# A change to a kernel

A Trainium2 kernel in raw Bass. Each change is traced through the code before it is run; then its result is given, and at the end why.

## The inputs

From the reference program:

~~~python
kernel_name = 'mk_adaln_ffn_d2_seqx_r8_4b042a'
~~~

The reference program's inputs, by name, type and shape:

~~~text
x: float32 [64, 32, 512]
itok_B_0_7: int32 [64]
itok_B_2182_4065: int32 [64]
itok_B_8_3872: int32 [64]
_lenS: int32 [64]
L0_cond_W_sess: float32 [8, 32, 64]
L0_cond_b_sess: float32 [8, 64]
L0_cond_W2: float32 [64, 32]
L0_cond_b2: float32 [32]
L0_ffn_W_base: float32 [512, 512]
L0_ffn_b_base: float32 [512]
L0_ffn_W_router: float32 [8, 512]
L0_ffn_A: float32 [8, 16, 512]
L0_ffn_B: float32 [8, 512, 16]
L1_cond_log_dt: float32 [32]
L1_cond_C: float32 [32, 64, 2]
L1_cond_log_A_real: float32 [32, 64]
L1_cond_A_imag: float32 [32, 64]
L1_cond_D: float32 [32]
L1_ffn_up: float32 [16, 32, 128]
L1_ffn_down: float32 [16, 128, 32]
L1_ffn_perm: int32 [512]
~~~

## The kernel

This version passes the check below. Parts that the changes do not touch are left out, as marked.

~~~python
from contextlib import ExitStack
import concourse.bass as bass
from concourse import mybir
P = 128
ALU = mybir.AluOpType
ACT = mybir.ActivationFunctionType
F32 = mybir.dt.float32
F16 = mybir.dt.float16
BF16 = mybir.dt.bfloat16
I32 = mybir.dt.int32
AX_X = mybir.AxisListType.X
ROUND = 1.5 * 2.0 ** 23
LOG2E = 1.4426950408889634
LN2_HI, LN2_LO = 0.693359375, -2.12194440e-4
EXP_COEFFS = [1 / 5040, 1 / 720, 1 / 120, 1 / 24, 1 / 6, 1 / 2, 1.0]
TWO_PI_PARTS = (6.28125, 1.9340515136718750e-3, 1.2556660176e-6)
HALF_PI = 1.5707963267948966
PI_BELOW = 3.1415925
BIG = 3.0e38
def adaln_ffn_kernel(nc, x, x_steps, sess_id, sess_chan_by4, seq_len, conv_len, w_sess, b_sess, w2, b2, w_base_t, b_base_c,
                     low_router_t, lora_b_t, log_dt, c_ri, log_a_re, a_im, d_skip, up, down, perm_c, perm_h, out):
    B, C, T = x.shape
    NS, _, HID = w_sess.shape
    NE = low_router_t.shape[1] - P
    RANK = P // NE
    NST = a_im.shape[1]
    NH, DH, M = up.shape
    KC = T // P
    NT = B * C // T
    TOK = T
    BPG = P // C
    NG = B // BPG
    GPT = NG // NT
    BPT = B // NT
    PAIRS = BPT // 2
    LR = P + NE
    CPQ = C // 4
    NA = 2
    CPA = C // NA
    TOKA = CPA * B
    HQ = NH // 4
    KLEN = T + P
    NI, NJ = 16, 32
    NL = NJ + 2 * NI
    k_rev = nc.dram_tensor("k_rev", [C, 2, KLEN], F16, kind="Internal")
    y_rows = [nc.dram_tensor(f"y_rows{a}", [2 * T, TOKA], F16, kind="Internal") for a in range(NA)]
    out_rows = out.rearrange("a t g h b -> (a t) (g h b)")
    with ExitStack() as ctx:
        def sb(name, shape, dt=F32):
            return ctx.enter_context(nc.sbuf_tensor(name, shape, dt))
        def sem(name):
            return ctx.enter_context(nc.semaphore(name))
# ... lines 53 to 64 left out
        ramp = sb("ramp", [P, NE])
        sc_w = sb("sc_w", [P, 2 * NG], I32)
        row_w = sb("row_w", [P, NG], I32)
        cmask = sb("cmask", [P, NG])
        quad_iota = sb("quad_iota", [P, BPG])
        quad_hot = sb("quad_hot", [P, BPG])
        cmask4 = sb("cmask4", [P, NG, BPG])
        w_raw = sb("w_raw", [P, NG, HID])
        w_bd = sb("w_bd", [P, NG // 2, BPG, HID])
        sid_e = sb("sid_e", [NS, B], I32)
        onehot_e = sb("onehot_e", [NS, 2, B // 2])
# ... lines 76 to 97 left out
        orow_sb = sb("orow_sb", [P, NA, HQ], I32)
        x_sb = sb("x_sb", [P, NG, T])
        hid0 = sb("hid0", [P, 8, T])
        c0 = hid0[:, 4:8, :]
# ... lines 102 to 147 left out
        def toep(h, part):
            if h < C // 4:
                t = toep_0[:, h]
            elif h < C // 2:
                t = (ph, turns)[h // 4 - 2].rearrange("p h l -> p (h l)").bitcast(F16)
                t = t.rearrange("p (n two l) -> p n two l", two=2, l=T)[:, h % 4]
            else:
                t = x_sb[:, h - C // 2, :].bitcast(F16).rearrange("p (two l) -> p two l", two=2)
            return t if part is None else t[:, part, :] if part == 0 else t[:, part, :].bitcast(BF16)
        y32 = w_raw[:, :, :].rearrange("p n h -> p (n h)").rearrange("p (n c k b) -> p n c k b", n=2, c=2, k=KC)
        def y_part(quarter, part):
            if quarter % 2 == 1:
                return c0_lo[:, part].bitcast(F16)
            t = w_bd[:, :, :, :].rearrange("p n b h -> p (n b h)").bitcast(F16)
            return t.rearrange("p (two k n) -> p two k n", two=2, k=KC)[:, part]
        def y_pair(n, part):
            j = n % (CPQ // 2)
            return y_part(n // (CPQ // 2), part)[:, :, 2 * B * j:2 * B * (j + 1)].rearrange("p k (c b) -> p c k b", c=2)
        def stacked(a, h):
            if a == 0:
                return toep(h, None).rearrange("p two l -> p (two l)")
            t = (w_bd[:, :, :, :].rearrange("p n b h -> p (n b h)"), None, tables[:, 0:2048], tables[:, 2048:4096])[h // 4]
            if h // 4 == 1:
                t = (wb_hi, wb_lo)[h % 4 // 2].rearrange("p k t -> p (k t)").bitcast(F16)
                return t[:, TOKA * (h % 2):TOKA * (h % 2 + 1)]
            return t.bitcast(F16)[:, TOKA * (h % 4):TOKA * (h % 4 + 1)]
        hid1 = hid0
        ot = u[:, :, :, :, :].rearrange("p a k h b -> p (a k h b)").rearrange("p (n t) -> p n t", t=TOKA)
        bank = [ctx.enter_context(nc.psum_tensor(f"bank{i}", [P, 512], F32)) for i in range(8)]
# ... lines 177 to 186 left out
        s_b2 = sem("s_b2")
        s_ct = sem("s_ct")
        s_tu = sem("s_tu")
        s_k4p = sem("s_k4p")
        s_bs = sem("s_bs")
        s_w2 = sem("s_w2")
        s_x = [sem(f"s_x{i}") for i in range(NG)]
        s_wb = sem("s_wb")
        s_ar = sem("s_ar")
# ... lines 196 to 203 left out
        s_row = sem("s_row")
        s_wg = [sem(f"s_wg{i}") for i in range(NG)]
        s_wbd = sem("s_wbd")
        s_ohe = sem("s_ohe")
# ... lines 208 to 259 left out
        def ring(n):
            return ps_f[unit[n] % 2]
        def wait_filled(eng, n):
            eng.wait_ge(s_fd[unit[n] % 2], unit[n] // 2 + 1)
        def wait_freed(eng, n):
            eng.wait_ge(s_ff[unit[n] % 2], unit[n] // 2 + 1)
        def wait_free(eng, n):
            if unit[n] >= 2:
                eng.wait_ge(s_ff[unit[n] % 2], unit[n] // 2)
        def filled(ins, n):
            ins.then_inc(s_fd[unit[n] % 2], 1)
        def freed(ins, n):
            ins.then_inc(s_ff[unit[n] % 2], 1)
# ... lines 273 to 282 left out
        def _(sp):
            sp.dma_start(sc_w[:, :], bass.AP(tensor=sess_chan_by4.tensor, offset=0, ap=[[2 * NG, BPG], [0, C], [1, 2 * NG]])
                         ).then_inc(s_idx, 16)
            xg = x.rearrange("(g b) c t -> g (b c) t", b=BPG)
# ... lines 287 to 304 left out
            def load_steps(g):
                if g >= 2:
                    sp.wait_ge(s_res[g - 2], 32)
                    sp.wait_ge(s_ul, KC * (g - 1))
                sp.dma_start(u[:, g % 2].rearrange("p k h b -> p k (h b)"),
                             x_steps[g].rearrange("(k p) h b -> p k (h b)", p=P)).then_inc(s_xt[g], 16)
            def store_result(g):
                for i in (KC - 2, KC - 1):
                    wait_freed(sp, f"oc{g}{i}")
                for a in range(NA):
                    sp.dma_start(out[a, :, g].rearrange("(k p) h b -> p k (h b)", p=P),
                                 u[:, g % 2, :, CPA * a:CPA * (a + 1), :].rearrange("p k h b -> p k (h b)")).then_inc(s_res[g], 16)
# ... lines 317 to 319 left out
            load_steps(1)
            for i in range(3 * GPT, NG):
                sp.dma_start(x_sb[:, i, :], xg[i]).then_inc(s_x[i], 16)
            for r in range(4):
# ... lines 324 to 334 left out
            def load_toeplitz(g):
                for h in range(CPQ * g, CPQ * (g + 1)):
                    src = bass.AP(tensor=k_rev, offset=2 * h * KLEN, ap=[[1, P], [KLEN, 2], [1, T]])
                    sp.dma_start(toep(h, None), src).then_inc(s_tp[h // 4], 16)
            def store_rows(g):
                sp.wait_ge(s_ye, (g + 1) * CPQ // 2)
                for part in range(2):
                    sp.dma_start(y_rows[g // 2][T * part:T * (part + 1), TOK * (g % 2):TOK * (g % 2 + 1)].rearrange(
                        "(k p) n -> p k n", p=P), y_part(g, part)).then_inc(s_ys[g], 16)
# ... lines 344 to 347 left out
            store_result(2)
            sp.wait_ge(s_hd, 2 * NG)
            load_toeplitz(2)
            load_toeplitz(3)
# ... lines 352 to 355 left out
        def _(pool):
# ... lines 357 to 378 left out
            def session_weights(i):
                nc.gpsimd.indirect_dma_start(
                    out=w_raw[:, i, :], out_offset=None, in_=w_sess.rearrange("e c h -> (e c) h"),
                    in_offset=bass.IndirectOffsetOnAxis(ap=row_w[:, i:i + 1], axis=0)).then_inc(s_wg[i], 16)
            for i in range(NG):
                session_weights(i)
            def stack_up():
                pool.wait_ge(s_up, 1)
                nc.gpsimd.tensor_tensor(up_st[:, :, :], up_t, up_st[:, :, :], ALU.subtract).then_inc(s_up, 1)
            pool_chain = [0]
            def then(ins):
                pool_chain[0] += 1
                ins.then_inc(s_pch, 1)
                pool.wait_ge(s_pch, pool_chain[0])
            def kernel_gain():
                G = nc.gpsimd
# ... lines 395 to 417 left out
            def cond_lo(n):
                g, i = n // GPT, n % GPT
                pool.wait_ge(s_ch, n + 1)
                nc.gpsimd.tensor_tensor(c0_lo[:, g % 2, :, P * i:P * (i + 1)], c0[:, n % 4, :].rearrange("p (k n) -> p k n", k=KC),
                                        c0_hi[:, g % 2, :, P * i:P * (i + 1)], ALU.subtract).then_inc(s_cl, 1)
            def result_lo(g, i):
                pool.wait_ge(s_uf, KC * g + i + 1)
                b = slice(BPT * g, BPT * (g + 1))
                nc.gpsimd.tensor_tensor(u_lo[:, i, :, b], u[:, g % 2, i], u_hi[:, i, :, b], ALU.subtract).then_inc(s_ul, 1)
# ... lines 427 to 432 left out
                    kernel_gain()
                if g == 1:
                    pool.wait_ge(s_kf, 1)
                    nc.gpsimd.tensor_tensor(decay, k4t[:, 0, :].unsqueeze(2).broadcast_to([P, C, NJ + NI]),
                                            lgrid[:, 0:NJ + NI].unsqueeze(1).broadcast_to([P, C, NJ + NI]), ALU.mult).then_inc(s_kd0, 1)
                if g >= 1:
                    for i in range(KC):
                        result_lo(g - 1, i)
                if g == 2:
                    stack_up()
            for i in range(KC):
                result_lo(NT - 1, i)
            pool.wait_ge(s_yrow, 1)
            for a in range(NA):
                for q in range(2):
                    pool.wait_ge(s_ys[2 * a + q], 32)
                for j in range(NH // 2):
                    nc.gpsimd.indirect_dma_start(
                        out=stacked(a, 2 * j), out_offset=None, in_=y_rows[a][:, :],
                        in_offset=bass.IndirectOffsetOnAxis(ap=yrow_sb[:, j:j + 1], axis=0)).then_inc(s_yg[NH // 2 * a + j], 16)
            for g in range(NT):
                pool.wait_ge(s_res[g], 32)
            for n in range(NA * HQ):
                pool.wait_ge(s_oe, 2 * (n + 1))
                nc.gpsimd.indirect_dma_start(
                    out=out_rows, out_offset=bass.IndirectOffsetOnAxis(ap=orow_sb[:, n // HQ, n % HQ:n % HQ + 1], axis=0),
                    in_=ot[:, n % 4, :], in_offset=None, compute_op=ALU.add).then_inc(s_add[n % 4], 16)
            for i in range(4):
                pool.wait_ge(s_add[i], 16 * NA * HQ // 4)
        @block.scalar
        def _(act):
            act.dma_start(sid_e[:, :], sess_even_odd.broadcast_to([NS, B])).then_inc(s_bs, 16)
            act.dma_start(bs_sb[:, :], b_sess).then_inc(s_bs, 16)
            act.dma_start(b2_col[:, :], bass.AP(tensor=b2.tensor, offset=0, ap=[[0, BPG], [1, C], [1, 1]])).then_inc(s_b2, 16)
            act.wait_ge(s_z0, 1)
            for i in range(2):
                act.dma_start(w2_bd[HID * i:HID * (i + 1), C * i:C * (i + 1)], w2).then_inc(s_w2, 16)
            def cond_bias(n):
                if n == 0:
                    act.wait_ge(s_b2, 16)
                act.wait_ge(s_hu, n + 1)
                if n >= 2:
                    act.wait_ge(s_tu, n - 1)
                nc.scalar.activation(c_t[:, n % 2, :], ps_g[:, :], ACT.Identity, bias=b2_col[:, 0:1]).then_inc(s_ct, 1)
            def gelus(g):
                for n in range(GPT * g, GPT * (g + 1)):
                    for m in (2 * n, 2 * n + 1):
                        act.wait_ge(s_hd, m + 1)
                        if m >= 4:
                            act.wait_ge(s_hu, m // 2 - 1)
                        nc.scalar.activation(hid0[:, m % 4, :], ps_h[m % 3][:, :], ACT.Gelu,
                                             bias=bias_h[:, m:m + 1]).then_inc(s_hg, 1)
                    if n > GPT * g:
                        cond_bias(n - 1)
                cond_bias(n)
            act.wait_ge(s_ff[unit["bias"] % 2], 1)
            def cond_hi(n):
                g, i = n // GPT, n % GPT
                act.wait_ge(s_cv, n + 1)
                if g >= 2 and i == 0:
                    wait_filled(act, f"oc{g - 2}{KC - 1}")
                nc.scalar.copy(c0_hi[:, g % 2, :, P * i:P * (i + 1)],
                               c0[:, n % 4, :].rearrange("p (k n) -> p k n", k=KC)).then_inc(s_ch, 1)
            gelus(0)
            act.wait_ge(s_ar, 16)
            nc.scalar.copy(ar_hi[:, :, :], ar_t).then_inc(s_wh, 1)
            for n in range(GPT):
                cond_hi(n)
            act.wait_ge(s_wb, 32)
            nc.scalar.copy(wb_hi[:, :, :], wb_t).then_inc(s_wh, 1)
            nc.scalar.copy(b_hi[:, :], b_t).then_inc(s_wh, 1)
            act.wait_ge(s_ka, 1)
            nc.scalar.activation(ksin[:, 0, :], ks[:, 5, 0:NST], ACT.Sin)
            nc.scalar.activation(ksin[:, 1, :], ks[:, 5, 0:NST], ACT.Sin, scale=0.5).then_inc(s_kb, 1)
            for g in range(NT):
                if g + 1 < NT:
                    gelus(g + 1)
                    for n in range(GPT * (g + 1), GPT * (g + 2)):
                        cond_hi(n)
                wait_filled(act, f"hw{g}")
                if g >= 1:
                    wait_filled(act, f"oc{g - 1}{KC - 1}")
                nc.scalar.copy(hwt_hi[:, :], ring(f"hw{g}")[:, :]).then_inc(s_hwt, 1)
                if g == 0:
                    act.wait_ge(s_kf, 1)
                    for cols, bias in ((slice(0, NJ), offs[:, 0:1]), (slice(NJ, NJ + NI), halves[:, 2:3]),
                                       (slice(NJ + NI, NL), halves[:, 0:1])):
                        last = nc.scalar.activation(turns[:, :, cols], ph[:, :, cols], ACT.Identity, bias=bias, scale=1.0 / (4 * HALF_PI))
                    last.then_inc(s_kt0, 1)
                if g == 1:
                    act.wait_ge(s_ka, 2)
                    act.wait_ge(s_kd0, 1)
                    for cols, bias in ((slice(0, NJ), offs[:, 1:2]), (slice(NJ, NJ + NI), halves[:, 2:3]),
                                       (slice(NJ + NI, NL), halves[:, 1:2])):
                        nc.scalar.activation(turns[:, :, cols], ph[:, :, cols], ACT.Sin, bias=bias)
                    nc.scalar.activation(decay, decay, ACT.Exp).then_inc(s_kb, 1)
                    act.wait_ge(s_upd, 64)
                    act.wait_ge(s_idn, 4)
                    nc.scalar.activation(up_st[:, :, :], up_t, ACT.Identity, scale=low_half[:, 0:1]).then_inc(s_up, 1)
                for i in range(KC):
                    wait_freed(act, f"oc{g}{i}")
                    nc.scalar.copy(u_hi[:, i, :, BPT * g:BPT * (g + 1)], u[:, g % 2, i]).then_inc(s_uf, 1)
            for n in range(C // 2):
                quarter, j = n // (CPQ // 2), n % (CPQ // 2)
                if quarter >= 2 and j == 0:
                    act.wait_ge(s_ys[quarter - 2], 32)
                act.wait_ge(s_yf, n + 1)
                nc.scalar.copy(y_pair(n, 0), y32[:, n % 2]).then_inc(s_yh, 1)
            for n in range(4 * NH):
                act.wait_ge(s_ud, n + 1)
                if n >= 8:
                    act.wait_ge(s_od, n // 4 - 1)
                nc.scalar.activation(hid1[:, n % 8, :], ps_u[n % 6][:, :], ACT.Gelu).then_inc(s_ug, 1)
        @block.vector
        def _(dve):
            V = nc.vector
            chain = [0]
            def link(ins):
                chain[0] += 1
                ins.then_inc(s_dch, 1)
                dve.wait_ge(s_dch, chain[0])
            dve.wait_ge(s_cst, 1)
            link(V.tensor_scalar(chan_int[:, :], p_int[:, :], C - 1, None, ALU.bitwise_and))
            link(V.tensor_scalar(par_int[:, :], p_int[:, :], 5, 1, ALU.logical_shift_right, ALU.bitwise_and))
            link(V.tensor_copy(chan_of_p[:, :], chan_int[:, :]))
            link(V.tensor_copy(parity[:, 1:2], par_int[:, :]))
            dve.wait_ge(s_idx, 16)
            V.tensor_scalar(row_w[:, :], sc_w[:, 0:NG], float(C), chan_of_p[:, 0:1], ALU.mult, ALU.add).then_inc(s_row, 1)
            link(V.tensor_scalar(lo_rows[:, :], parity[:, 1:2], float(T), None, ALU.mult))
            link(V.tensor_scalar(quad_int[:, :], p_int[:, :], 5, None, ALU.logical_shift_right))
            link(V.tensor_copy(quad_of_p[:, :], quad_int[:, :]))
            link(V.tensor_scalar(quad_hot[:, :], quad_iota[:, :], quad_of_p[:, 0:1], None, ALU.is_equal))
            link(V.tensor_scalar(cmask[:, :], sc_w[:, NG:2 * NG], chan_of_p[:, 0:1], None, ALU.is_gt))
            link(V.tensor_tensor(cmask4[:, :, :], cmask[:, :].unsqueeze(2).broadcast_to([P, NG, BPG]),
                                 quad_hot[:, :].unsqueeze(1).broadcast_to([P, NG, BPG]), ALU.mult))
            dve.wait_ge(s_bs, 32)
            V.tensor_scalar(onehot_e[:, :, :], sid_e[:, :].rearrange("e (b two) -> e two b", two=2), p_col[0:NS, 0:1], None,
                            ALU.is_equal).then_inc(s_ohe, 1)
            def exp_small(dst_p, dst_scale, z, tmp_k, tmp_r):
                link(V.tensor_scalar(tmp_k, z, LOG2E, ROUND, ALU.mult, ALU.add))
                link(V.tensor_scalar(tmp_k, tmp_k, ROUND, -126.0, ALU.subtract, ALU.max))
                link(V.scalar_tensor_tensor(tmp_r, tmp_k, -LN2_HI, z, ALU.mult, ALU.add))
                link(V.scalar_tensor_tensor(tmp_r, tmp_k, -LN2_LO, tmp_r, ALU.mult, ALU.add))
                V.tensor_scalar(dst_scale, tmp_k, 127.0, 2.0 ** 23, ALU.add, ALU.mult)
                link(V.tensor_scalar(dst_p, tmp_r, EXP_COEFFS[0], None, ALU.mult))
                for c in EXP_COEFFS[1:]:
                    link(V.scalar_tensor_tensor(dst_p, dst_p, c, tmp_r, ALU.add, ALU.mult))
            N1 = NST + 1
            def kernel_phases():
                dve.wait_ge(s_kin, 64)
                exp_small(ks[:, 2, 0:N1], ksc[:, 0:N1], kz[:, :], ks[:, 0, 0:N1], ks[:, 1, 0:N1])
                link(V.scalar_tensor_tensor(ke[:, :], ks[:, 2, 0:N1], 1.0, ksc[:, 0:N1].bitcast(F32), ALU.add, ALU.mult))
                dt = ke[:, NST:N1]
                link(V.tensor_scalar(re, ke[:, 0:NST], dt, -1.0, ALU.mult, ALU.mult))
                link(V.tensor_scalar(im, kai[:, :], dt, None, ALU.mult))
                link(V.tensor_scalar(ks[:, 4, 0:NST], im, 1.0 / (4 * HALF_PI), ROUND, ALU.mult, ALU.add))
                link(V.tensor_scalar(ks[:, 4, 0:NST], ks[:, 4, 0:NST], ROUND, None, ALU.subtract))
                src = im
                for part in TWO_PI_PARTS:
                    link(V.scalar_tensor_tensor(ks[:, 5, 0:NST], ks[:, 4, 0:NST], -part, src, ALU.mult, ALU.add))
                    src = ks[:, 5, 0:NST]
                V.tensor_scalar(ks[:, 5, 0:NST], src, -PI_BELOW, PI_BELOW, ALU.max, ALU.min).then_inc(s_ka, 1)
            def kernel_exp():
                link(V.tensor_scalar(kz[:, 0:NST], re, -87.0, None, ALU.max))
                exp_small(ks[:, 2, 0:NST], ksc[:, 0:NST], kz[:, 0:NST], ks[:, 0, 0:NST], ks[:, 1, 0:NST])
                scale = ksc[:, 0:NST].bitcast(F32)
                link(V.tensor_scalar(ks[:, 3, 0:NST], scale, 1.0, None, ALU.subtract))
                link(V.tensor_tensor(em1, ks[:, 2, 0:NST], scale, ALU.mult))
                link(V.tensor_tensor(em1, em1, ks[:, 3, 0:NST], ALU.add))
                link(V.tensor_scalar(ex, em1, 1.0, None, ALU.add))
                V.tensor_scalar(exm2, ex, -2.0, None, ALU.mult)
                V.tensor_copy(k4[:, 0, 1, :], re)
                V.tensor_copy(k4[:, 1, 1, :], im)
                link(V.tensor_scalar(ar, ke[:, 0:NST], -1.0, None, ALU.mult))
                link(V.tensor_tensor(inv, ar, ar, ALU.mult))
                link(V.tensor_tensor(t1, ai, ai, ALU.mult))
                link(V.tensor_tensor(inv, inv, t1, ALU.add))
                link(V.tensor_scalar(inv, inv, 0.5, None, ALU.mult))
                V.reciprocal(inv, inv).then_inc(s_ke, 1)
            def weights(n):
                dve.wait_ge(s_wg[n], 16)
                if n >= NG // 2:
                    dve.wait_ge(s_hd, 2 * (n - NG // 2 + 1))
                V.tensor_tensor(w_bd[:, n % (NG // 2), :, :], w_raw[:, n, :].unsqueeze(1).broadcast_to([P, BPG, HID]),
                                cmask4[:, n, :].unsqueeze(2).broadcast_to([P, BPG, HID]), ALU.mult).then_inc(s_wbd, 1)
            wait_filled(dve, "bias")
            ins = V.tensor_copy(bias_h[:, :], ring("bias")[:, 0:B // 2])
            freed(ins, "bias")
            def cond_out(n):
                g, i = n // GPT, n % GPT
                dve.wait_ge(s_tu, n + 1)
                if n >= 4:
                    dve.wait_ge(s_cl, n - 3)
                m = tmask[:, :, BPG * n:BPG * (n + 1)].unsqueeze(3).broadcast_to([P, KC, BPG, C])
                V.tensor_tensor(c0[:, n % 4, :].rearrange("p (k b s) -> p k b s", k=KC, s=C),
                                ps_c[n % 2][:, :].rearrange("p (k b s) -> p k b s", k=KC, s=C), m, ALU.mult).then_inc(s_cv, 1)
            def turned_lo(g):
                dve.wait_ge(s_hwt, g + 1)
                ins = V.tensor_tensor(hwt_lo[:, :], ring(f"hw{g}")[:, :], hwt_hi[:, :], ALU.subtract)
                freed(ins, f"hw{g}")
            def low_rank(g, i):
                return ps_h[i] if g == NT - 1 else ring(f"lr{g}{i}")
            def wide(a):
                return a.unsqueeze(2).broadcast_to([P, GPT, NE])
            ramps = ramp[:, :].unsqueeze(1).broadcast_to([P, GPT, NE])
            def top(logits, m, first, hot):
                link(V.tensor_reduce(rs[:, m, :], logits, AX_X, ALU.max))
                link(V.tensor_tensor(rt[:, 0], logits, wide(rs[:, m, :]), ALU.is_equal))
                link(V.tensor_tensor(rt[:, 0], rt[:, 0], ramps, ALU.mult))
                link(V.tensor_reduce(rs[:, first, :], rt[:, 0], AX_X, ALU.max))
                link(V.tensor_tensor(rt[:, hot], ramps, wide(rs[:, first, :]), ALU.is_equal))
            def route_top(g):
                for i in range(2):
                    if g == NT - 1:
                        dve.wait_ge(s_lr3, i + 1)
                    else:
                        wait_filled(dve, f"lr{g}{i}")
                    link(V.tensor_copy(lg[:, 2 * i:2 * i + 2, :],
                                       low_rank(g, i)[:, 0:2 * LR].rearrange("p (s n) -> p s n", n=LR)[:, :, P:LR]))
                top(lg[:, :, :], 0, 4, 1)
                link(V.scalar_tensor_tensor(rt[:, 2], rt[:, 1], -BIG, lg[:, :, :], ALU.mult, ALU.add))
                top(rt[:, 2], 1, 5, 3)
            def route_exp(g):
                link(V.tensor_tensor(rs[:, 2, :], rs[:, 1, :], rs[:, 0, :], ALU.subtract))
                link(V.tensor_scalar(rs[:, 2, :], rs[:, 2, :], -87.0, None, ALU.max))
                exp_small(re_[:, 2, :], re_i[:, :], rs[:, 2, :], re_[:, 0, :], re_[:, 1, :])
                link(V.scalar_tensor_tensor(rs[:, 3, :], re_[:, 2, :], 1.0, re_i[:, :].bitcast(F32), ALU.add, ALU.mult))
            def route_weights(g):
                link(V.tensor_scalar(rs[:, 6, :], rs[:, 3, :], 0.5, 0.5, ALU.mult, ALU.add))
                link(V.reciprocal(rs[:, 6, :], rs[:, 6, :]))
                link(V.tensor_tensor(rs[:, 7, :], rs[:, 6, :], rs[:, 3, :], ALU.mult))
                link(V.tensor_tensor(rt[:, 1], rt[:, 1], wide(rs[:, 6, :]), ALU.mult))
                link(V.tensor_tensor(rt[:, 3], rt[:, 3], wide(rs[:, 7, :]), ALU.mult))
                link(V.tensor_tensor(rt[:, 4], rt[:, 1], rt[:, 3], ALU.add))
                if g >= 1:
                    wait_filled(dve, f"hw{g - 1}")
                for i in range(2):
                    ins = V.tensor_tensor(
                        hw[:, 2 * i:2 * i + 2, :].rearrange("p s (e r) -> p s e r", e=NE),
                        low_rank(g, i)[:, 0:2 * LR].rearrange("p (s n) -> p s n", n=LR)[:, :, 0:P].rearrange("p s (e r) -> p s e r", e=NE),
                        rt[:, 4, 2 * i:2 * i + 2, :].unsqueeze(3).broadcast_to([P, 2, NE, RANK]), ALU.mult)
                    if g == NT - 1:
                        ins.then_inc(s_hw3, 1)
                    else:
                        freed(ins, f"lr{g}{i}")
            def kernel_tables():
                dve.wait_ge(s_k4p, 1)
                link(V.tensor_copy(k4t[:, :, :], ps_g[:, 0:4 * C].rearrange("p (a h) -> p a h", a=4)))
                V.tensor_tensor(ph[:, :, :], k4t[:, 1, :].unsqueeze(2).broadcast_to([P, C, NL]),
                                lgrid[:, :].unsqueeze(1).broadcast_to([P, C, NL]), ALU.mult).then_inc(s_kf, 1)
            def kernel_turns():
                dve.wait_ge(s_kt0, 1)
                link(V.tensor_scalar(turns[:, :, :], turns[:, :, :], ROUND, ROUND, ALU.add, ALU.subtract))
            def kernel_reduced(i):
                link(V.scalar_tensor_tensor(ph[:, :, :], turns[:, :, :], -TWO_PI_PARTS[i], ph[:, :, :], ALU.mult, ALU.add))
            def kernel_bounds():
                for cols, lo, hi in regions:
                    last = V.tensor_scalar(ph[:, :, cols], ph[:, :, cols], lo, hi, ALU.max, ALU.min)
                last.then_inc(s_ka, 1)
            def kernel_factors():
                dve.wait_ge(s_kb, 2)
                sines = turns
                link(V.tensor_tensor(coarse, sines[:, :, NJ + NI:NL],
                                     k4t[:, 2, :].unsqueeze(2).broadcast_to([P, C, NI]), ALU.mult))
                link(V.tensor_tensor(coarse2, sines[:, :, NJ:NJ + NI],
                                     k4t[:, 3, :].unsqueeze(2).broadcast_to([P, C, NI]), ALU.mult))
                link(V.tensor_tensor(coarse, coarse, coarse2, ALU.add))
                link(V.tensor_tensor(coarse, coarse, decay[:, :, NJ:NJ + NI], ALU.mult))
                V.tensor_tensor(fine, sines[:, :, 0:NJ], decay[:, :, 0:NJ], ALU.mult).then_inc(s_kt, 1)
            def kernel_out():
                dve.wait_ge(s_dbc, 16)
                link(V.tensor_scalar(last_p[:, :], p_col[0:NI, :], float(NI - 1), None, ALU.is_equal))
                link(V.tensor_scalar(d_bc[:, :], d_bc[:, :], last_p[:, 0:1], None, ALU.mult))
                HALF = C // 2
                for i in range(2):
                    dve.wait_ge(s_kd, i + 1)
                    link(V.tensor_copy(k_sb[:, HALF * i:HALF * (i + 1), :],
                                       ps_c[i][0:NI, :].rearrange("p (h j) -> p h j", j=NJ)))
                link(V.tensor_tensor(k_sb[:, :, NJ - 1], k_sb[:, :, NJ - 1], d_bc[:, :], ALU.add))
                link(V.tensor_copy(k_half[:, :, 0, :], k_sb))
                V.tensor_tensor(k_half[:, :, 1, :].bitcast(BF16), k_sb, k_half[:, :, 0, :], ALU.subtract).then_inc(s_ks, 1)
            def result(g, i):
                if i == 0:
                    dve.wait_ge(s_xt[g], 16)
                wait_filled(dve, f"oc{g}{i}")
                v = u[:, g % 2, i]
                ins = V.scalar_tensor_tensor(v, ring(f"oc{g}{i}")[:, :].rearrange("p (b s) -> p s b", s=C), bb_col[:, i:i + 1], v,
                                             ALU.add, ALU.add)
                freed(ins, f"oc{g}{i}")
            def set_rows():
                dve.wait_ge(s_l1, 96)
                link(V.tensor_scalar(permh_sb[:, :], permh_sb[:, :], P - 1, None, ALU.bitwise_xor))
                V.tensor_scalar(yrow_sb[:, :], permh_sb[:, :], lo_rows[:, 0:1], None, ALU.add)
                for a in range(NA):
                    last = V.tensor_scalar(orow_sb[:, a, :], perm_sb[:, :], float(T * a), None, ALU.add)
                last.then_inc(s_yrow, 1)
            for n in range(GPT):
                weights(n)
            def offsets():
                for i, v in enumerate((0.25, HALF_PI)):
                    V.tensor_scalar(offs[:, i:i + 1], p_col[:, :], P / 2.0, v, ALU.is_lt, ALU.mult)
                link(V.tensor_scalar(offs[:, 2:4], p_col[:, :].broadcast_to([P, 2]), P / 2.0, -HALF_PI, ALU.is_lt, ALU.mult))
                V.tensor_scalar(offs[:, 2:3], offs[:, 2:3], -PI_BELOW, None, ALU.add)
                link(V.tensor_scalar(offs[:, 3:4], offs[:, 3:4], PI_BELOW, None, ALU.add))
            dve.wait_ge(s_seq, 16)
            link(V.tensor_tensor(tmask[:, :, :], step_of[:, :].unsqueeze(2).broadcast_to([P, KC, B]),
                                 seq_sb[:, :].unsqueeze(1).broadcast_to([P, KC, B]), ALU.is_lt))
            kernel_phases()
            offsets()
            for n in range(GPT):
                cond_out(n)
            dve.wait_ge(s_wh, 1)
            V.tensor_tensor(ar_lo[:, :, :], ar_t, ar_hi[:, :, :], ALU.subtract).then_inc(s_wl, 1)
            for n in range(GPT, 2 * GPT):
                weights(n)
            kernel_exp()
            dve.wait_ge(s_clen, 16)
            V.tensor_tensor(lmask[:, :, :], rstep_of[:, :].unsqueeze(2).broadcast_to([P, KC, B]),
                            clen_sb[:, :].unsqueeze(1).broadcast_to([P, KC, B]), ALU.is_lt)
            dve.wait_ge(s_bb, 16)
            for g in range(NT - 1):
                route_top(g)
                cond_out(GPT * (g + 1))
                route_exp(g)
                cond_out(GPT * (g + 1) + 1)
                route_weights(g)
                cond_out(GPT * (g + 1) + 2)
                cond_out(GPT * (g + 1) + 3)
                if g == 0:
                    dve.wait_ge(s_wh, 3)
                    V.tensor_tensor(b_lo[:, :], b_t, b_hi[:, :], ALU.subtract).then_inc(s_wl, 1)
                turned_lo(g)
                if g == 0:
                    kernel_tables()
                if g + 2 < NT:
                    for n in range(GPT * (g + 2), GPT * (g + 3)):
                        weights(n)
                if g == 0:
                    result(g, 0)
                    kernel_turns()
                    result(g, 1)
                    kernel_reduced(0)
                    result(g, 2)
                    kernel_reduced(1)
                    result(g, 3)
                    kernel_reduced(2)
                    kernel_bounds()
                if g == 1:
                    result(g, 0)
                    set_rows()
                    result(g, 1)
                    result(g, 2)
                    result(g, 3)
                    kernel_factors()
            result(NT - 2, 0)
            route_top(NT - 1)
            result(NT - 2, 1)
            kernel_out()
            route_exp(NT - 1)
            result(NT - 2, 2)
            route_weights(NT - 1)
            result(NT - 2, 3)
            turned_lo(NT - 1)
            for i in range(KC):
                result(NT - 1, i)
            def conv_out(n):
                dve.wait_ge(s_cd, 2 * (n + 1))
                if n >= 2:
                    dve.wait_ge(s_ye, n - 1)
                V.tensor_tensor(y32[:, n % 2], ps_y[n % 2][:, :].rearrange("p (c k b) -> p c k b", c=2, k=KC),
                                lmask[:, :, :].unsqueeze(1).broadcast_to([P, 2, KC, B]), ALU.mult).then_inc(s_yf, 1)
            def conv_lo(n):
                dve.wait_ge(s_yh, n + 1)
                V.tensor_tensor(y_pair(n, 1), y32[:, n % 2], y_pair(n, 0), ALU.subtract).then_inc(s_ye, 1)
            def both_halves(m):
                a, q = m // HQ, m % HQ
                for j in range(2 * q, 2 * q + 2):
                    dve.wait_ge(s_yg[NH // 2 * a + j], 16)
                    first, second = stacked(a, 2 * j), stacked(a, 2 * j + 1)
                    V.tensor_copy(second[0:P // 2, :], first[P // 2:P, :])
                    V.tensor_copy(second[P // 2:P, :], first[P // 2:P, :]).then_inc(s_s2, 1)
                    dve.wait_ge(s_s2, NH // 2 * a + j + 1)
                    V.tensor_copy(first[P // 2:P, :], first[0:P // 2, :]).then_inc(s_st, 1)
            def heads_out(n):
                dve.wait_ge(s_od, n + 1)
                m = n // 2
                if m >= 4 and n % 2 == 0:
                    dve.wait_ge(s_add[m % 4], 16 * (m // 4))
                v = ot[:, m % 4, :].rearrange("p (g h b) -> p h g b", g=NT, h=CPA)[:, CPQ * (n % 2):CPQ * (n % 2 + 1)]
                V.tensor_copy(v, ps_o[n % 2][:, :].rearrange("p (h g b) -> p h g b", h=CPQ, g=NT)).then_inc(s_oe, 1)
            conv_out(0)
            for n in range(C // 2):
                if n + 1 < C // 2:
                    conv_out(n + 1)
                conv_lo(n)
                if n == C // 2 - 3:
                    both_halves(0)
            for g in range(NT):
                dve.wait_ge(s_res[g], 32)
            both_halves(1)
            both_halves(2)
            for n in range(2 * NA * HQ):
                heads_out(n)
                if n % 2 == 1 and n // 2 + 3 < NA * HQ:
                    both_halves(n // 2 + 3)
        @block.tensor
        def _(pe):
            mm = nc.tensor.matmul
            def cond_first(n):
                pe.wait_ge(s_x[n], 16)
                pe.wait_ge(s_wbd, n + 1)
                for i in range(2):
                    m = 2 * n + i
                    if m >= 3:
                        pe.wait_ge(s_hg, m - 2)
                    mm(ps_h[m % 3][:, :], w_bd[:, n % (NG // 2), 2 * i:2 * i + 2, :], x_sb[:, n, :],
                       start=True, stop=True).then_inc(s_hd, 1)
            def cond_turned(n):
                pe.wait_ge(s_ct, n + 1)
                if n >= 2:
                    pe.wait_ge(s_cv, n - 1)
                for k in range(KC):
                    last = nc.tensor.transpose(ps_c[n % 2][:, P * k:P * (k + 1)], c_t[:, n % 2, P * k:P * (k + 1)], ident[:, :])
                last.then_inc(s_tu, 1)
            def cond(g):
                cond_first(GPT * g)
                for n in range(GPT * g, GPT * (g + 1)):
                    if n + 1 < GPT * (g + 1):
                        cond_first(n + 1)
                    if n > GPT * g:
                        cond_turned(n - 1)
                    pe.wait_ge(s_hg, 2 * (n + 1))
                    if n == 0:
                        pe.wait_ge(s_w2, 32)
                    else:
                        pe.wait_ge(s_ct, n)
                    for i in range(2):
                        last = mm(ps_g[2 * C * i:2 * C * (i + 1), :], w2_bd[:, :], hid0[:, (2 * n + i) % 4, :],
                                  start=True, stop=True)
                    last.then_inc(s_hu, 1)
            pe.wait_ge(s_ohe, 1)
            for i in range(2):
                last = mm(ring("bias")[HID * i:HID * (i + 1), 0:B // 2], bs_sb[:, :], onehot_e[:, i, :], start=True, stop=True)
            filled(last, "bias")
            pe.wait_ge(s_idn, 2)
            cond(0)
            cond_turned(GPT - 1)
            pe.wait_ge(s_wl, 1)
            def low_rank(g):
                for i in range(2):
                    if g == NT - 1:
                        acc = ps_h[i]
                        pe.wait_ge(s_hg, NG * 2)
                    else:
                        acc = ring(f"lr{g}{i}")
                        wait_free(pe, f"lr{g}{i}")
                    for s in range(2):
                        pe.wait_ge(s_cl, GPT * g + 2 * i + s + 1)
                        tok = slice(P * (2 * i + s), P * (2 * i + s + 1))
                        for k in range(KC):
                            for c, w in ((c0_hi, ar_hi), (c0_hi, ar_lo), (c0_lo, ar_hi)):
                                last = mm(acc[:, LR * s:LR * (s + 1)], c[:, g % 2, k, tok], w[:, k, :],
                                          start=(k == 0 and c is c0_hi and w is ar_hi), stop=(k == KC - 1 and c is c0_lo))
                    if g == NT - 1:
                        last.then_inc(s_lr3, 1)
                    else:
                        filled(last, f"lr{g}{i}")
            def low_rank_turned(g):
                if g == NT - 1:
                    pe.wait_ge(s_hw3, 2)
                else:
                    for i in range(2):
                        pe.wait_ge(s_ff[unit[f"lr{g}{i}"] % 2], unit[f"lr{g}{i}"] // 2 + 1)
                wait_free(pe, f"hw{g}")
                for s in range(GPT):
                    last = nc.tensor.transpose(ring(f"hw{g}")[:, P * s:P * (s + 1)], hw[:, s, :], ident[:, :])
                filled(last, f"hw{g}")
            def linear(g, i):
                acc = ring(f"oc{g}{i}")
                wait_free(pe, f"oc{g}{i}")
                out_steps = slice(P * i, P * (i + 1))
                for k in range(KC):
                    for w, c in ((wb_hi, c0_hi), (wb_hi, c0_lo), (wb_lo, c0_hi)):
                        mm(acc[:, :], w[:, k, out_steps], c[:, g % 2, k, :],
                           start=(k == 0 and w is wb_hi and c is c0_hi), stop=False, skip_group_check=True)
                if i == 0:
                    pe.wait_ge(s_ff[unit[f"hw{g}"] % 2], unit[f"hw{g}"] // 2 + 1)
                for w, h in ((b_hi, hwt_hi), (b_hi, hwt_lo), (b_lo, hwt_hi)):
                    last = mm(acc[:, :], w[:, out_steps], h[:, :], start=False, stop=(w is b_lo), skip_group_check=True)
                filled(last, f"oc{g}{i}")
            for g in range(NT - 1):
                low_rank(g)
                cond(g + 1)
                low_rank_turned(g)
                cond_turned(GPT * (g + 2) - 1)
                if g == 0:
                    pe.wait_ge(s_k4, 1)
                    pe.wait_ge(s_ke, 1)
                    for a in range(4):
                        last = nc.tensor.transpose(ps_g[:, C * a:C * (a + 1)],
                                                   k4[:, a, :, :].rearrange("h c n -> h (c n)"), ident[0:C, 0:C])
                    last.then_inc(s_k4p, 1)
                    pe.wait_ge(s_wbl, 1)
                    pe.wait_ge(s_wl, 2)
                linear(g, 0)
                if g == 0:
                    pe.wait_ge(s_kf, 1)
                if g == NT - 2:
                    low_rank(NT - 1)
                    pe.wait_ge(s_kt, 1)
                    pe.wait_ge(s_cv, NG)
                    for i in range(2):
                        for h in range(C // 2):
                            hh = C // 2 * i + h
                            last = mm(ps_c[i][0:NI, NJ * h:NJ * (h + 1)], coarse[:, hh, :], fine[:, hh, :], start=True, stop=True)
                        last.then_inc(s_kd, 1)
                for i in range(1, KC):
                    linear(g, i)
            low_rank_turned(NT - 1)
            for i in range(KC):
                linear(NT - 1, i)
            def conv(h):
                pe.wait_ge(s_tp[h // 4], 64)
                if h % 2 == 0 and h >= 4:
                    pe.wait_ge(s_yf, h // 2 - 1)
                acc = ps_y[(h // 2) % 2][:, KC * B * (h % 2):KC * B * (h % 2 + 1)]
                for part, v in ((0, u_hi), (1, u_hi), (0, u_lo)):
                    if h == 0 and v is u_lo:
                        pe.wait_ge(s_ul, NT * KC)
                    for d in range(KC):
                        block_d = slice(P * (KC - 1 - d), P * (KC - d))
                        last = mm(acc[:, B * d:KC * B], toep(h, part)[:, block_d], v[:, 0:KC - d, h, :],
                                  start=(d == 0 and part == 0 and v is u_hi), stop=(d == KC - 1 and v is u_lo),
                                  skip_group_check=True)
                last.then_inc(s_cd, 1)
            def rise(n):
                a, h, half = n // (2 * NH), n % (2 * NH) // 8 * 4 + n % 4, n % 8 // 4
                if n % 8 == 0:
                    pe.wait_ge(s_st, NH // 2 * a + h // 2 + 2)
                if n == 4:
                    pe.wait_ge(s_yf, C // 2)
                if n >= 6:
                    pe.wait_ge(s_ug, n - 5)
                mm(ps_u[n % 6][:, :], up_st[:, h, :], stacked(a, h)[:, TOK * half:TOK * (half + 1)],
                   start=True, stop=True).then_inc(s_ud, 1)
            def falls(n):
                q = n % (2 * HQ) // 2
                pe.wait_ge(s_ug, 4 * (n + 1))
                if n >= 2:
                    pe.wait_ge(s_oe, n - 1)
                for i in range(4):
                    last = mm(ps_o[n % 2][DH * i:DH * (i + 1), :], down_sb[:, 4 * q + i, :], hid1[:, (4 * n + i) % 8, :],
                              start=True, stop=True)
                last.then_inc(s_od, 1)
            pe.wait_ge(s_uf, NT * KC)
            for h in range(C):
                conv(h)
            pe.wait_ge(s_l1, 96)
            pe.wait_ge(s_up, 2)
            for n in range(4):
                rise(n)
            for n in range(NH):
                for i in range(4):
                    if 4 * (n + 1) + i < 4 * NH:
                        rise(4 * (n + 1) + i)
                falls(n)
def kernel(**inputs):
    import numpy as _np
    import concourse.bacc as _bacc
    from concourse import mybir as _mybir
    from concourse.bass_utils import run_bass_kernel_spmd as _run
    v = {name: _np.asarray(a) for name, a in inputs.items()}
    low = v["L0_ffn_A"].reshape(-1, v["L0_ffn_A"].shape[2])
    laid_out = {
        "x": v["x"],
        "x_steps": v["x"].reshape(4, -1, *v["x"].shape[1:]).transpose(0, 3, 2, 1),
        "sess_id": v["itok_B_0_7"],
        "sess_chan_by4": _np.concatenate([v["itok_B_0_7"].reshape(-1, 4).T, v["_lenS"].reshape(-1, 4).T], axis=1),
        "seq_len": v["itok_B_2182_4065"],
        "conv_len": v["itok_B_8_3872"],
        "w_sess": v["L0_cond_W_sess"],
        "b_sess": v["L0_cond_b_sess"],
        "w2": v["L0_cond_W2"],
# ... lines 1016 to 1032 left out
    for name, a in laid_out.items():
        a = _np.ascontiguousarray(a)
        arrays[f"in_{name}"] = a
        args.append(nc.dram_tensor(f"in_{name}", a.shape, _mybir.dt.from_np(a.dtype), kind="ExternalInput").ap())
    batches, channels, steps = v["x"].shape
    res = nc.dram_tensor("out_dram", (2, steps, 4, channels // 2, batches // 4), _mybir.dt.float32, kind="ExternalOutput").ap()
# ... lines 1039 to 1042 left out
~~~

## The check

Each version is built for the chip and then run in the instruction-level simulator with its race detector on. The run must end, and the outputs must be finite and agree with the reference within bounds. A version can fail by a data race, a semaphore race, a deadlock, NaN or inf, wrong values, a read of memory that it has not written, or a refusal by the build. The simulator fills memory that was never written with NaN and refuses most reads of bytes that still belong to an earlier tile. The race detector takes semaphore waits and drains, with what follows from them, as order. Queue order serves between TensorE's matmuls and transposes, except in the row-tile case below; on another engine it does not order a compute instruction's write after an earlier compute instruction's read, whatever the distance. It also counts as data races, when nothing orders them, two engines on one PSUM bank and 32-partition quadrant, reads included; two matmuls from different row tiles of one tiling mode into one bank and quadrant; and two Pool instructions in which different Q7 cores both read or both write the same 16 partitions, the cores being counted from each operand's start partition. A wait on an engine's compute instruction covers its earlier compute instructions. Most reads of SBUF or PSUM bytes last written under another tensor's name are refused, padding included.

## Change 1, to the kernel above

~~~diff
--- before.py
+++ after.py
@@ -507,7 +507,7 @@
             for g in range(NT):
                 if g + 1 < NT:
                     gelus(g + 1)
-                    for n in range(GPT * (g + 1), GPT * (g + 2)):
+                    for n in range(GPT * (g + 1), GPT * (g + 2) - (g < NT - 2)):
                         cond_hi(n)
                 wait_filled(act, f"hw{g}")
                 if g >= 1:
@@ -532,6 +532,8 @@
                 for i in range(KC):
                     wait_freed(act, f"oc{g}{i}")
                     nc.scalar.copy(u_hi[:, i, :, BPT * g:BPT * (g + 1)], u[:, g % 2, i]).then_inc(s_uf, 1)
+                    if i == 0 and g < NT - 2:
+                        cond_hi(GPT * (g + 2) - 1)
             for n in range(C // 2):
                 quarter, j = n // (CPQ // 2), n % (CPQ // 2)
                 if quarter >= 2 and j == 0:
@@ -751,24 +753,28 @@
                             clen_sb[:, :].unsqueeze(1).broadcast_to([P, KC, B]), ALU.is_lt)
             dve.wait_ge(s_bb, 16)
             for g in range(NT - 1):
+                if g + 2 < NT:
+                    weights(GPT * (g + 2))
                 route_top(g)
                 cond_out(GPT * (g + 1))
                 route_exp(g)
                 cond_out(GPT * (g + 1) + 1)
                 route_weights(g)
                 cond_out(GPT * (g + 1) + 2)
-                cond_out(GPT * (g + 1) + 3)
                 if g == 0:
                     dve.wait_ge(s_wh, 3)
                     V.tensor_tensor(b_lo[:, :], b_t, b_hi[:, :], ALU.subtract).then_inc(s_wl, 1)
+                if g == NT - 2:
+                    cond_out(NG - 1)
                 turned_lo(g)
                 if g == 0:
                     kernel_tables()
                 if g + 2 < NT:
-                    for n in range(GPT * (g + 2), GPT * (g + 3)):
+                    result(g, 0)
+                    cond_out(GPT * (g + 1) + 3)
+                    for n in range(GPT * (g + 2) + 1, GPT * (g + 3)):
                         weights(n)
                 if g == 0:
-                    result(g, 0)
                     kernel_turns()
                     result(g, 1)
                     kernel_reduced(0)
@@ -778,7 +784,6 @@
                     kernel_reduced(2)
                     kernel_bounds()
                 if g == 1:
-                    result(g, 0)
                     set_rows()
                     result(g, 1)
                     result(g, 2)
@@ -787,11 +792,11 @@
             result(NT - 2, 0)
             route_top(NT - 1)
             result(NT - 2, 1)
-            kernel_out()
             route_exp(NT - 1)
             result(NT - 2, 2)
             route_weights(NT - 1)
             result(NT - 2, 3)
+            kernel_out()
             turned_lo(NT - 1)
             for i in range(KC):
                 result(NT - 1, i)
@@ -855,9 +860,8 @@
                     last = nc.tensor.transpose(ps_c[n % 2][:, P * k:P * (k + 1)], c_t[:, n % 2, P * k:P * (k + 1)], ident[:, :])
                 last.then_inc(s_tu, 1)
             def cond(g):
-                cond_first(GPT * g)
                 for n in range(GPT * g, GPT * (g + 1)):
-                    if n + 1 < GPT * (g + 1):
+                    if n + 1 < NG:
                         cond_first(n + 1)
                     if n > GPT * g:
                         cond_turned(n - 1)
@@ -875,6 +879,7 @@
                 last = mm(ring("bias")[HID * i:HID * (i + 1), 0:B // 2], bs_sb[:, :], onehot_e[:, i, :], start=True, stop=True)
             filled(last, "bias")
             pe.wait_ge(s_idn, 2)
+            cond_first(0)
             cond(0)
             cond_turned(GPT - 1)
             pe.wait_ge(s_wl, 1)
@@ -924,7 +929,8 @@
                 low_rank(g)
                 cond(g + 1)
                 low_rank_turned(g)
-                cond_turned(GPT * (g + 2) - 1)
+                if g == NT - 2:
+                    cond_turned(NG - 1)
                 if g == 0:
                     pe.wait_ge(s_k4, 1)
                     pe.wait_ge(s_ke, 1)
@@ -935,6 +941,8 @@
                     pe.wait_ge(s_wbl, 1)
                     pe.wait_ge(s_wl, 2)
                 linear(g, 0)
+                if g < NT - 2:
+                    cond_turned(GPT * (g + 2) - 1)
                 if g == 0:
                     pe.wait_ge(s_kf, 1)
                 if g == NT - 2:
~~~

### Trace

1. The diff, hunk by hunk.
   - ACT: for g < NT-2 the pre-loop drops the last `cond_hi`. It now follows the `u_hi` copy of i == 0 (`c0_hi`, s_cv, s_ch).
   - DVE: `weights(GPT*(g+2))` moves to the top of the round (`w_bd`, s_wbd).
   - DVE: the fourth `cond_out` moves behind `result(g, 0)`, or before `turned_lo` for g == NT-2 (`c0`, `ps_c`, s_cv).
   - DVE: `result(g, 0)` moves ahead of the remaining weights. `kernel_out` moves behind `result(NT-2, 3)`.
   - PE: `cond` no longer starts with its own `cond_first`. It issues the next round's first one at its last n (`ps_h`, s_hd), and `cond_first(0)` goes before `cond(0)`.
   - PE: `cond_turned(GPT*(g+2)-1)` moves from before the k4 transposes to after `linear(g, 0)` for g < NT-2 (s_ct, s_cv, `ps_c`, s_tu).

2. Sizes. The four-way split of `x_steps` and the `h // 4` indexing with CPQ = C//4 fit C = 32, BPG = 4, B = 64, T = 512. Then NG = 16, NT = 4, GPT = 4, KC = 4.

3. Does early `weights(8)` overwrite a live `w_bd` slot? Slot 8 % 8 = 0 was read by `cond_first(0)`. `dve.wait_ge(s_hd, 2 * (n - NG // 2 + 1))` gives 2, which covers both its matmuls. For `weights(12)` the value is 10, reached by `cond_first(4)`, which is long issued. The s_wbd order is still n order: 8, then 9 to 11, then 12. Closed.

4. Can PE stall at `cond_first(8)` inside `cond(1)`, n = 7? It needs s_wbd >= 9, supplied by `weights(8)` ahead of `route_top(0)`. It needs s_hg >= 14 and 15 for m = 16, 17, and ACT produces those from m = 13, 14. The gelu of m = 14 asks s_hu >= 6, given by n = 5. At n = 11, `cond_first(12)` needs s_wbd 13, raised at the top of g = 1. At n = 15 the guard `n + 1 < NG` is false. No stall.

5. Does the delayed n = 7 close a cycle? `linear(0, 0)` needs hw0 freed, hence `turned_lo(0)`, hence ACT's `hwt_hi` copy. ACT reaches it after `cond_hi(4..6)`, needing s_cv 7. `cond_out(6)` needs s_tu 7, which comes from `cond_turned(6)` inside `cond(1)`. DVE then waits s_k4p in `kernel_tables`, which PE gives before `linear(0, 0)`. `result(0, 0)` follows that linear, and `cond_out(7)` waits s_tu 8 from the moved `cond_turned(7)`. PE next waits s_kf, already issued by DVE. ACT's `cond_hi(7)` waits s_cv 8 behind the oc00 release. Pool's `cond_lo(7)` then gives s_cl 8 for `low_rank(1)`. No cycle appears in the printed lines.

6. `c0_hi` reuse: `cond_hi(11)` writes half 0, columns 384 to 511. The guard `wait_filled(act, f"oc{g - 2}{KC - 1}")` sits at i == 0, in `cond_hi(8)`, earlier on ACT. `cond_out(n)` still waits s_cl >= n-3, so `c0` slots are safe. The `c_t` slot is guarded by `act.wait_ge(s_tu, n - 1)`: `cond_bias(9)` needs 8, which is `cond_turned(7)`. These accesses are ordered.

7. What left PE's path with the moved `cond_turned(7)`? Its first line is `pe.wait_ge(s_ct, n + 1)`, i.e. s_ct >= 8. Right after its old place, for g == 0, come four transposes into `ps_g[:, C * a:C * (a + 1)]`. The same tensor holds the output of `cond(1)`'s n = 7 matmuls, which `cond_bias(7)` reads on ACT: `nc.scalar.activation(c_t[:, n % 2, :], ps_g[:, :], ...)` with `.then_inc(s_ct, 1)`, making 8. The old wait was therefore also the release of `ps_g`.

8. Does another wait stand in for it? PE's waits between the n = 7 matmuls and the transposes are these.
   - Inside n = 7, `pe.wait_ge(s_ct, n)` is only 7, before the write, so it covers `cond_bias(6)`.
   - `low_rank_turned(0)` waits for lr00 and lr01 to be freed by `route_weights(0)`. That DVE work follows `cond_out(4)` and `cond_out(5)`, needing s_tu 6, hence s_ct 6.
   - `wait_free(pe, "hw0")` concerns an earlier ring unit, released by DVE by then.
   - `pe.wait_ge(s_ke, 1)` comes from `kernel_exp`, before the DVE round loop.
   - `pe.wait_ge(s_k4, 1)` comes from the Pool gain, whose body is partly left out (kernel_gain). Its visible ACT input, the two Sin activations raising s_kb to 1, is issued before `gelus(1)`.

   The Pool branch is not fully printed, but `if g == 1` after it waits s_kf, which itself needs s_k4; a gain placed after `cond_lo(7)` would need `cond_hi(7)` and so `linear(0, 0)`, later on PE. No printed line carries s_ct 8 to the transposes.

9. ACT's side: `cond_bias(7)` waits s_hu >= 8, raised by the n = 7 matmuls, and s_tu >= 6, raised earlier on PE. After that, PE's transposes and ACT's read of 512 columns are free of each other. They touch the same columns 0 to 127 and the same bank and quadrants. The Trainium skill's PSUM page says TensorE writing while ScalarE reads one bank and quadrant is a collision, with no hardware arbitration; a semaphore must separate them. The waits s_wbl, s_wl 2 and the hwt release all stand after the transposes, too late.

10. Remaining places. At g == NT-2, `cond_turned(15)` stays before `linear`, and s_cv 16 is awaited before `ps_c` is reused for the kernel products. Later `kernel_out` keeps its s_kd waits and precedes `turned_lo(3)`; PE's `low_rank_turned(3)` needs s_hw3 and, by `wait_free`, the release of oc22 by `result(2, 2)`, both issued earlier. The next `ps_g` write at n = 8 waits s_ct 8, and s_kf orders it after DVE's read.

11. Forecast: the fault is the unordered k4 transposes against `cond_bias(7)` on `ps_g`. Nothing seen orders them on any schedule, so a race report should precede any value comparison. Wrong values in `c_t` would be only the consequence. The unprinted gain body is the residual doubt.

Verdict before the run: it fails with a data race (chance of passing: 7 in 100).

### Result

The version deadlocked.

~~~text
DeadlockException: Deadlock detected!
simulate(): machine quiescent with 22 timeline(s) still parked — deadlock:
  core 0 I-1751: parked on SemWait { wait: SyncWait { sync_type: semaphore, id: 152, ant_name: Some("s_wbd"), wait_mode: sem_ge_imm, wait_value: Some(5), wait_reg: None }, receive_overhead_ns: 12 }
  core 0 I-239: parked on SemWait { wait: SyncWait { sync_type: semaphore, id: 159, ant_name: Some("s_ch"), wait_mode: sem_ge_imm, wait_value: Some(1), wait_reg: None }, receive_overhead_ns: 35 }
[cut]
~~~

## Trying a fix

The cut message parks PE on s_wbd >= 5 and, likely, Pool's `cond_lo(0)` on s_ch >= 1. The changed guard `n + 1 < NG` makes `cond(0)` call `cond_first(4)` at n = 3, before `cond_turned(2)`. DVE raises s_wbd only to 4, then stands in `cond_out(2)` on s_tu >= 3, which that `cond_turned(2)` would give; `weights(4)` comes after the `cond_out` loop. ACT waits in `cond_bias(3)` for s_hu 4, before `cond_hi(0)`. The change pulled forward `weights(8)` and `weights(12)`, not `weights(4)`. A repair must issue it before the first `cond_out`; slot 4 is unused, and the early `cond_first` stays. Steps 7 to 9 also found a missing release: PE needs s_ct 8 before the k4 transposes overwrite `ps_g`.

~~~diff
--- before.py
+++ after.py
@@ -729,5 +729,5 @@
                     last = V.tensor_scalar(orow_sb[:, a, :], perm_sb[:, :], float(T * a), None, ALU.add)
                 last.then_inc(s_yrow, 1)
-            for n in range(GPT):
+            for n in range(GPT + 1):
                 weights(n)
             def offsets():
@@ -746,5 +746,5 @@
             dve.wait_ge(s_wh, 1)
             V.tensor_tensor(ar_lo[:, :, :], ar_t, ar_hi[:, :, :], ALU.subtract).then_inc(s_wl, 1)
-            for n in range(GPT, 2 * GPT):
+            for n in range(GPT + 1, 2 * GPT):
                 weights(n)
             kernel_exp()
@@ -933,4 +933,5 @@
                     cond_turned(NG - 1)
                 if g == 0:
+                    pe.wait_ge(s_ct, 2 * GPT)
                     pe.wait_ge(s_k4, 1)
                     pe.wait_ge(s_ke, 1)
~~~

`weights(4)` waits only for s_wg[4], so s_wbd reaches 5 before DVE needs any s_tu, and the count order stays 0 to 15. The added s_ct wait of 8 needs s_hu 8 and s_tu 6, both already issued on PE, so it closes no cycle and restores the `ps_g` release. The remaining doubt is the later `kernel_out`, whose buffers may share memory in left-out lines. Chance of passing: 83 in 100.

The patched version passed the check.

The run confirms that the cycle is gone and that the version with both mends passes; it was not run on a chip. No version with the early `weights(4)` but without the s_ct wait was run, so the `ps_g` race rests on reading, with the body of `kernel_gain` left out. The patch cures the deadlock. PE can no longer start the k4 transposes before `cond_bias(7)`, and DVE now waits for s_wg[4] before `kernel_phases` and the first `cond_out`. "A repair must issue it before the first `cond_out`" is too strong: before `cond_out(2)` suffices.

## Why change 1 failed

The rule that decides comes from the code: each queue stops at an unmet wait, so a count must not be awaited ahead of work that its producer needs first. The debugging page of the Trainium skill names unsatisfiable waits as a cause of hangs, so a chip would hang too (not run).

In the passing kernel, `n + 1 < GPT * (g + 1)` kept `cond_first(4)` out of `cond(0)`.

The trace in hindsight. Step 4 asked about `cond_first(8)` inside `cond(1)` and answered "No stall"; step 5 then sought a cycle only around n = 7. Neither took the first trip, `cond(0)` at n = 3, so step 5's "No cycle appears in the printed lines" is false. Step 3 had even called `cond_first(4)` "long issued", and that is the call that hangs. The assumption was that the early `weights` at the top of each DVE round supplied every moved `cond_first`; `weights(GPT * (g + 2))` starts at 8. Setting `for n in range(GPT):` before `weights(n)` against the count that `cond_first(4)` awaits, and `cond_out(2)` against `cond_turned(2)`, would have shown it.

Step 11's forecast of a race report did not come true, as PE never reaches the k4 transposes. The race of steps 7 to 9 is a sound reading that the failing run neither shows nor refutes. The patched version carries `pe.wait_ge(s_ct, 2 * GPT)` before those transposes and so closes it; that wait plays no part in the deadlock.

To carry over. When a loop guard is widened so that one engine prefetches the next round's block, trace round 0 as well: check that the producer of that block stands, on its own queue, before any wait that depends on the prefetching engine's work after the prefetch.
